# First version: a fused pre-LN block (GQA attention with RoPE, then a ternary SwiGLU FFN) on five hand-synchronised engines

A Trainium2 kernel in raw Bass, reviewed for correctness before it was run.

## The reference

~~~python
import numpy as np
import jax
import jax.numpy as jnp
def _softmax(x, axis=-1):
    return jax.nn.softmax(x, axis=axis)
def _gelu(x):
    return jax.nn.gelu(x, approximate=True)
def _silu(x):
    return jax.nn.silu(x)
def _sigmoid(x):
    return jax.nn.sigmoid(x)
def _layernorm(x, axis=-1, eps=1e-05):
    m = jnp.mean(x, axis=axis, keepdims=True)
    v = jnp.var(x, axis=axis, keepdims=True)
    return (x - m) / jnp.sqrt(v + eps)
def _scatter_add(tgt, idx, src, axis=0):
    return tgt.at[idx].add(src)
def _segment_sum(src, seg, n):
    return jax.ops.segment_sum(src, seg, n)
kernel_name = 'mk_seq_preln_d1_jaxref_r8_1aa4ef'
def setup_inputs(seed: int=0):
    np.random.seed(seed)
    _w = jnp.asarray
    def _L0_attn_setup():
        import jax, jax.numpy as jnp
        import numpy as np
        B, S, D = (2, 256, 256)
        N_HEADS, N_KV_HEADS = (16, 4)
        HEAD_DIM = D // N_HEADS
        def _apply_rope(xh, positions):
            Dh = xh.shape[-1]
            half = Dh // 2
            freqs = 1.0 / 10000.0 ** (jnp.arange(half, dtype=jnp.float32) / half)
            angles = positions[:, None].astype(jnp.float32) * freqs[None, :]
            cos, sin = (jnp.cos(angles), jnp.sin(angles))
            xp = xh.reshape(*xh.shape[:-1], half, 2)
            x0, x1 = (xp[..., 0], xp[..., 1])
            r0 = x0 * cos - x1 * sin
            r1 = x0 * sin + x1 * cos
            return jnp.stack([r0, r1], axis=-1).reshape(xh.shape)
        key = jax.random.key(seed)
        ks = jax.random.split(key, 5)
        x = jax.random.normal(ks[0], (B, S, D), dtype=jnp.float32)
        W_q = jax.random.normal(ks[1], (D, D), dtype=jnp.float32) * 0.02
        W_k = jax.random.normal(ks[2], (D, N_KV_HEADS * HEAD_DIM), dtype=jnp.float32) * 0.02
        W_v = jax.random.normal(ks[3], (D, N_KV_HEADS * HEAD_DIM), dtype=jnp.float32) * 0.02
        W_o = jax.random.normal(ks[4], (D, D), dtype=jnp.float32) * 0.02
        return {'x': x, 'W_q': W_q, 'W_k': W_k, 'W_v': W_v, 'W_o': W_o}
    _L0_attn_in = _L0_attn_setup()
    def _L0_ffn_setup():
        import jax, jax.numpy as jnp
        import numpy as np
        D_MODEL = 256
        HIDDEN = int(2 * D_MODEL * 4 / 3)
        def ternary_quant(w):
            s = jnp.mean(jnp.abs(w))
            q = jnp.clip(jnp.round(w / s), -1.0, 1.0) * s
            return w + jax.lax.stop_gradient(q - w)
        key = jax.random.key(seed)
        k0, k1, k2, k3 = jax.random.split(key, 4)
        x = jax.random.normal(k0, (4, 512, D_MODEL), dtype=jnp.float32)
        std_in = 1.0 / np.sqrt(D_MODEL)
        std_h = 1.0 / np.sqrt(HIDDEN)
        w1 = jax.random.uniform(k1, (HIDDEN, D_MODEL), jnp.float32, -std_in, std_in)
        w3 = jax.random.uniform(k2, (HIDDEN, D_MODEL), jnp.float32, -std_in, std_in)
        w2 = jax.random.uniform(k3, (D_MODEL, HIDDEN), jnp.float32, -std_h, std_h)
        return {'x': x, 'w1': w1, 'w3': w3, 'w2': w2}
    _L0_ffn_in = _L0_ffn_setup()
    _d = {'L0_attn_x': _L0_attn_in['x'], 'L0_attn_W_q': _L0_attn_in['W_q'], 'L0_attn_W_k': _L0_attn_in['W_k'], 'L0_attn_W_v': _L0_attn_in['W_v'], 'L0_attn_W_o': _L0_attn_in['W_o'], 'L0_ffn_w1': _L0_ffn_in['w1'], 'L0_ffn_w3': _L0_ffn_in['w3'], 'L0_ffn_w2': _L0_ffn_in['w2']}
    _x0 = _d['L0_attn_x']
    _d['L0_attn_x'] = jax.random.normal(jax.random.fold_in(jax.random.key(seed), 1), (4, 256, 256), dtype=_x0.dtype)
    del _x0
    return _d
def reference(L0_attn_x, L0_attn_W_q, L0_attn_W_k, L0_attn_W_v, L0_attn_W_o, L0_ffn_w1, L0_ffn_w3, L0_ffn_w2):
    def _L0_attn_ref(x, W_q, W_k, W_v, W_o):
        import jax, jax.numpy as jnp
        import numpy as np
        B, S, D = (2, 256, 256)
        N_HEADS, N_KV_HEADS = (16, 4)
        HEAD_DIM = D // N_HEADS
        def _apply_rope(xh, positions):
            Dh = xh.shape[-1]
            half = Dh // 2
            freqs = 1.0 / 10000.0 ** (jnp.arange(half, dtype=jnp.float32) / half)
            angles = positions[:, None].astype(jnp.float32) * freqs[None, :]
            cos, sin = (jnp.cos(angles), jnp.sin(angles))
            xp = xh.reshape(*xh.shape[:-1], half, 2)
            x0, x1 = (xp[..., 0], xp[..., 1])
            r0 = x0 * cos - x1 * sin
            r1 = x0 * sin + x1 * cos
            return jnp.stack([r0, r1], axis=-1).reshape(xh.shape)
        b, s, d = x.shape
        positions = jnp.arange(s)
        rep = N_HEADS // N_KV_HEADS
        Q = (x @ W_q).reshape(b, s, N_HEADS, HEAD_DIM).transpose(0, 2, 1, 3)
        K = (x @ W_k).reshape(b, s, N_KV_HEADS, HEAD_DIM).transpose(0, 2, 1, 3)
        V = (x @ W_v).reshape(b, s, N_KV_HEADS, HEAD_DIM).transpose(0, 2, 1, 3)
        Qr = _apply_rope(Q, positions)
        K_rep = jnp.tile(K, (1, rep, 1, 1))
        V_rep = jnp.tile(V, (1, rep, 1, 1))
        Kr = _apply_rope(K_rep, positions)
        scores = jnp.einsum('bhqd,bhkd->bhqk', Qr, Kr) / HEAD_DIM ** 0.5
        weights = jax.nn.softmax(scores, axis=-1)
        out = jnp.einsum('bhqk,bhkd->bhqd', weights, V_rep)
        out = out.transpose(0, 2, 1, 3).reshape(b, s, d)
        return out @ W_o
    def _L0_ffn_ref(x, w1, w3, w2):
        import jax, jax.numpy as jnp
        import numpy as np
        D_MODEL = 256
        HIDDEN = int(2 * D_MODEL * 4 / 3)
        def ternary_quant(w):
            s = jnp.mean(jnp.abs(w))
            q = jnp.clip(jnp.round(w / s), -1.0, 1.0) * s
            return w + jax.lax.stop_gradient(q - w)
        w1q = ternary_quant(w1)
        w3q = ternary_quant(w3)
        w2q = ternary_quant(w2)
        h1 = jnp.einsum('bsd,hd->bsh', x, w1q)
        h3 = jnp.einsum('bsd,hd->bsh', x, w3q)
        g = jax.nn.silu(h1) * h3
        return jnp.einsum('bsh,dh->bsd', g, w2q)
    x = L0_attn_x
    x = x + _L0_attn_ref(_layernorm(x, axis=-1), L0_attn_W_q, L0_attn_W_k, L0_attn_W_v, L0_attn_W_o)
    x = x + _L0_ffn_ref(_layernorm(x, axis=-1), L0_ffn_w1, L0_ffn_w3, L0_ffn_w2)
    return x
_drawn_inputs = setup_inputs
def setup_inputs(seed=0):
    import zlib
    import numpy as np
    out = dict(_drawn_inputs(seed))
    spreads = {}
    factors = {'L0_attn_W_q': 8.0,
     'L0_attn_W_k': 8.0,
     'L0_attn_W_v': 8.0,
     'L0_attn_W_o': 8.0,
     'L0_ffn_w1': 6.838,
     'L0_ffn_w3': 6.662,
     'L0_ffn_w2': 6.673}
    for name, (base, spread) in spreads.items():
        noise = np.random.default_rng([zlib.crc32(name.encode()), seed]).standard_normal(out[name].shape)
        drawn = base * np.exp(spread * noise) if base else spread * noise
        out[name] = jnp.asarray(drawn.astype(out[name].dtype))
    for name, factor in factors.items():
        out[name] = (out[name] * factor).astype(out[name].dtype)
    return out
~~~

## The kernel

A first version; none has passed the check yet.

The kernel runs the whole layer in one program. LayerNorm, QKV, rotary embedding and softmax attention are pipelined over four batches, and a ternary-weight gated FFN follows over two groups of 512 tokens. Near-fp32 scores come from bf16 matmuls: each q and k is split into three bf16 parts stacked over 96 contraction rows, and three further rows carry the negated row maximum. The FFN uses exact ternary fp16 weights against high and low fp16 halves of the activations, with the scales folded into one factor at the end. Every cross-engine dependency is ordered by a counting semaphore that has a single producer.

~~~python
from contextlib import ExitStack
import numpy as np
import concourse.bass as bass
from concourse import mybir
F32 = mybir.dt.float32
BF16 = mybir.dt.bfloat16
F16 = mybir.dt.float16
ALU = mybir.AluOpType
ACT = mybir.ActivationFunctionType
AX = mybir.AxisListType
P = 128
NB, S, D = 4, 256, 256
NT = NB * S // P
HD, NKV, REP = 16, 4, 4
NH = NKV * REP
NQK = NH + NKV
QKV = D + 2 * NKV * HD
KC = D // P
HID = int(2 * D * 4 / 3)
CH = 6
HC = 114
HP = CH * HC
LAST = HID - (CH - 1) * HC
SLOT = 6 * HD
MROW = 3
EPS = 1e-5
GT = 512
NG = NB * S // GT
W3SHIFT = 2.0 ** -6
VW = 32
def build(nc, x, wqkv, wo, w1, w3, w2, consts, out):
    ctx = ExitStack()
    with ctx:
        def sb(name, shape, dt=F32):
            return ctx.enter_context(nc.sbuf_tensor(name, shape, dt))
        def sem(name):
            return ctx.enter_context(nc.semaphore(name))
        x_sb = sb("x_sb", [P, NT, D])
        x1 = sb("x1", [P, NT, D])
        wqkv_sb = sb("wqkv_sb", [P, KC, QKV])
        wo_sb = sb("wo_sb", [P, KC, D])
        cst = sb("cst", [P, P + 4 * HD])
        id32 = cst[:, 0:P]
        cos = cst[:, P:P + 2 * HD].rearrange("p (q d) -> p q d", q=2)
        sin = cst[:, P + 2 * HD:P + 4 * HD].rearrange("p (q d) -> p q d", q=2)
        idb = sb("idb", [P, P], BF16)
        idh = sb("idh", [P, P], F16)
        ones = sb("ones", [P, P])
        mhalf = sb("mhalf", [P, 2])
        st1 = sb("st1", [P, NT, 6])
        mv1 = sb("mv1", [P, NT, 2])
        rs1 = sb("rs1", [P, NT, 2])
        hn = sb("hn", [P, NT, D])
        hT = sb("hT", [P, 2, KC, P])
        ra = sb("ra", [P, 4, NQK * HD])
        rb = sb("rb", [P, 4, NQK * HD])
        rq = sb("rq", [P, 4, NQK * HD])
        r1 = sb("r1", [P, 4, NQK * HD])
        part = sb("part", [P, 4, NQK, 6, HD], BF16)
        vst = sb("vst", [P, NT, NKV, VW])
        qs = sb("qs", [P, 2, NH, S], BF16)
        ks = sb("ks", [P, 2, NKV, S], BF16)
        nmx = sb("nmx", [P, 2, NH])
        nmr = sb("nmr", [P, 2, NH])
        nms = sb("nms", [P, 2, MROW, NH], BF16)
        nmT = sb("nmT", [MROW * NH, 2, S], BF16)
        pt = sb("pt", [P, 3, REP, S])
        ot = sb("ot", [P, NKV, S])
        rden = sb("rden", [P, 2, NH])
        on = sb("on", [P, 2, REP, NKV, HD])
        oT = sb("oT", [P, 2, KC, P])
        st2 = sb("st2", [P, NT, 6])
        mv2 = sb("mv2", [P, NT, 2])
        rs2 = sb("rs2", [P, NT, 2])
        h2 = sb("h2", [P, 2, D])
        h2T = sb("h2T", [P, 2, KC, NB * S], F16)
        w1n = sb("w1n", [HC, CH, D])
        w3n = sb("w3n", [HC, CH, D])
        w2n = sb("w2n", [P, KC, HP])
        tern = sb("tern", [P, 3, CH * D], F16)
        tpos = sb("tpos", [P, CH * D], F16)
        wabs = sb("wabs", [P, CH * D], BF16)
        wsum = sb("wsum", [P, 3])
        scl = sb("scl", [P, 3])
        thr = sb("thr", [P, 3])
        nthr = sb("nthr", [P, 3])
        sgate = sb("sgate", [P, 1])
        sout = sb("sout", [P, 2])
        w1T = sb("w1T", [P, KC, HP], F16)
        w3T = sb("w3T", [P, KC, HP], F16)
        w2T = sb("w2T", [HC, CH, D], F16)
        u = sb("u", [HC, 2, GT])
        uv = sb("uv", [HC, 2, GT])
        g = sb("g", [HC, 2, GT])
        gT = sb("gT", [HC, 2, CH, GT], F16)
        y = sb("y", [P, 2, D])
        ps = ctx.enter_context(nc.psum_tensor("ps", [P, 8, 512], F32))
        def bank(i, n=512):
            return ps[:, i, 0:n]
        in_x = [sem(f"in_x{b}") for b in range(NB)]
        in_cst, in_wqkv, in_wo = sem("in_cst"), sem("in_wqkv"), sem("in_wo")
        in_w = [sem(f"in_w{i}") for i in range(3)]
        pool_init, dve_pad, idents = sem("pool_init"), sem("dve_pad"), sem("idents")
        dve_step, pool_step, act_step = sem("dve_step"), sem("pool_step"), sem("act_step")
        var1, rstd1, normed1 = sem("var1"), sem("rstd1"), sem("normed1")
        hT_psum, hT_ready, qkv_psum = sem("hT_psum"), sem("hT_ready"), sem("qkv_psum")
        rope_prod, v_ready, roped = sem("rope_prod"), sem("v_ready"), sem("roped")
        p0k_ready, p1k_ready = sem("p0k_ready"), sem("p1k_ready")
        p0_ready, r1_ready, p1_ready, parts_ready = sem("p0_ready"), sem("r1_ready"), sem("p1_ready"), sem("parts_ready")
        stack_psum, stack_act, stack_dve = sem("stack_psum"), sem("stack_act"), sem("stack_dve")
        max_psum, max_done, nms_ready = sem("max_psum"), sem("max_done"), sem("nms_ready")
        nmT_psum, nmT_ready, mrows = sem("nmT_psum"), sem("nmT_ready"), sem("mrows")
        score_psum, exp_done, pv_done = sem("score_psum"), sem("exp_done"), sem("pv_done")
        ot_ready, o_psum, on_ready = sem("ot_ready"), sem("o_psum"), sem("on_ready")
        oT_psum, oT_ready, wo_psum, x1_ready = sem("oT_psum"), sem("oT_ready"), sem("wo_psum"), sem("x1_ready")
        var2, rstd2, h2_ready, h2T_psum = sem("var2"), sem("rstd2"), sem("h2_ready"), sem("h2T_psum")
        h2hi, h2lo = sem("h2hi"), sem("h2lo")
        wsum_ready, wtot_psum, scale_ready, tern_ready = sem("wsum_ready"), sem("wtot_psum"), sem("scale_ready"), sem("tern_ready")
        wT_psum, wT_ready = sem("wT_psum"), sem("wT_ready")
        up_psum, tanh_done, g_ready, ghi, glo = sem("up_psum"), sem("tanh_done"), sem("g_ready"), sem("ghi"), sem("glo")
        down_psum, y_ready, stored = sem("down_psum"), sem("y_ready"), sem("stored")
        block = ctx.enter_context(nc.Block())
        @block.sync
        def _(sp):
            def load_x(b):
                sp.dma_start(x_sb[:, 2 * b:2 * b + 2, :],
                             x[b].rearrange("(t p) d -> p t d", p=P)).then_inc(in_x[b], 16)
            load_x(0)
            sp.dma_start(cst[:, :], consts).then_inc(in_cst, 16)
            for i, w in enumerate(wqkv):
                n0 = (0, D, D + NKV * HD)[i]
                sp.dma_start(wqkv_sb[:, :, n0:n0 + w.shape[1]],
                             w.rearrange("(k p) n -> p k n", p=P)).then_inc(in_wqkv, 16)
            for b in range(1, NB):
                load_x(b)
            sp.dma_start(wo_sb[:, :, :], wo.rearrange("(k p) n -> p k n", p=P)).then_inc(in_wo, 16)
            sp.wait_ge(dve_pad, 3)
            for i, (w, wn) in enumerate(((w1, w1n), (w3, w3n))):
                sp.dma_start(wn[:, 0:CH - 1, :],
                             w[0:(CH - 1) * HC, :].rearrange("(c p) d -> p c d", p=HC)).then_inc(in_w[i], 16)
                sp.dma_start(wn[0:LAST, CH - 1, :], w[(CH - 1) * HC:HID, :]).then_inc(in_w[i], 16)
            sp.dma_start(w2n[:, :, 0:HID], w2.rearrange("(k p) h -> p k h", p=P)).then_inc(in_w[2], 16)
            def max_rows(b):
                sp.wait_ge(nmT_ready, b + 1)
                for m in range(MROW):
                    sp.dma_start(qs[SLOT + m:SLOT + m + 1, b % 2, :, :],
                                 nmT[m * NH:(m + 1) * NH, b % 2, :]).then_inc(mrows, 16)
            for b in range(NB):
                max_rows(b)
            for t in range(NT):
                sp.wait_ge(y_ready, t + 1)
                sp.dma_start(out[t // 2, (t % 2) * P:(t % 2 + 1) * P, :], y[:, t % 2, :]).then_inc(stored, 16)
            sp.wait_ge(stored, 16 * NT)
        @block.gpsimd
        def _(pool):
            for n, (dst, value) in enumerate(((mhalf[:, :], -0.5), (vst[:, :, :, :], 0.0),
                                              (vst[:, :, :, HD:HD + 1], 1.0),
                                              (ks[SLOT:SLOT + MROW, :, :, :], 1.0), (ones[:, :], 1.0))):
                nc.gpsimd.memset(dst, value).then_inc(pool_init, 1)
                pool.wait_ge(pool_init, n + 1)
            steps = [0]
            def chain(ins):
                steps[0] += 1
                ins.then_inc(pool_step, 1)
                pool.wait_ge(pool_step, steps[0])
            def rsqrt(rs, var, b):
                sl = slice(2 * b, 2 * b + 2)
                chain(nc.gpsimd.tensor_scalar(rs[:, sl, 0], var[:, sl, 1], EPS, None, ALU.add))
                return nc.gpsimd.tensor_tensor(rs[:, sl, 1], rs[:, sl, 0], mhalf[:, :], ALU.pow)
            def rsqrt1(b):
                pool.wait_ge(var1, b + 1)
                rsqrt(rs1, mv1, b).then_inc(rstd1, 1)
            def rsqrt2(b):
                pool.wait_ge(var2, b + 1)
                rsqrt(rs2, mv2, b).then_inc(rstd2, 1)
            def split(t):
                i = t % 4
                q, k = part[:, i, 0:NH], part[:, i, NH:NQK]
                heads = lambda a: a[:, i].rearrange("p (h d) -> p h d", d=HD)
                pool.wait_ge(rope_prod, t + 1)
                nc.gpsimd.tensor_tensor(rq[:, i], ra[:, i], rb[:, i], ALU.add).then_inc(roped, 1)
                pool.wait_ge(roped, t + 1)
                nc.gpsimd.tensor_copy(k[:, :, 1:6:2, :], heads(rq)[:, NH:NQK].unsqueeze(2).broadcast_to([P, NKV, 3, HD])
                                      ).then_inc(p0k_ready, 1)
                pool.wait_ge(p0k_ready, t + 1)
                pool.wait_ge(p0_ready, t + 1)
                nc.gpsimd.tensor_tensor(heads(r1), heads(rq), part[:, i, :, 1, :], ALU.subtract).then_inc(r1_ready, 1)
                pool.wait_ge(r1_ready, t + 1)
                nc.gpsimd.tensor_copy(k[:, :, 0:5:4, :], heads(r1)[:, NH:NQK].unsqueeze(2).broadcast_to([P, NKV, 2, HD])
                                      ).then_inc(p1k_ready, 1)
                pool.wait_ge(p1k_ready, t + 1)
                nc.gpsimd.tensor_tensor(k[:, :, 2, :], heads(r1)[:, NH:NQK], k[:, :, 4, :], ALU.subtract
                                        ).then_inc(parts_ready, 1)
                pool.wait_ge(p1_ready, t + 1)
                nc.gpsimd.tensor_tensor(q[:, :, 5, :], heads(r1)[:, 0:NH], q[:, :, 4, :], ALU.subtract
                                        ).then_inc(parts_ready, 1)
            rsqrt1(0)
            rsqrt1(1)
            split(0)
            split(1)
            rsqrt1(2)
            rsqrt1(3)
            split(2)
            split(3)
            for b in range(NB):
                if b >= 1:
                    rsqrt2(b - 1)
                if b + 2 < NB:
                    split(2 * b + 4)
                    split(2 * b + 5)
            rsqrt2(NB - 1)
        @block.scalar
        def _(act):
            act.wait_ge(in_cst, 16)
            nc.scalar.activation(idb[:, :], id32, ACT.Copy).then_inc(idents, 1)
            nc.scalar.activation(idh[:, :], id32, ACT.Copy).then_inc(idents, 1)
            def evac_hT(t):
                act.wait_ge(hT_psum, t + 1)
                nc.scalar.activation(hT[:, t % 2].rearrange("p k n -> p (k n)"), bank(2 + t % 2, D), ACT.Copy).then_inc(hT_ready, 1)
            def evac_v(t):
                act.wait_ge(qkv_psum, t + 1)
                act.wait_ge(rope_prod, t + 1)
                if t == 0:
                    act.wait_ge(pool_init, 3)
                nc.scalar.activation(vst[:, t, :, 0:HD],
                                     bank(6 + t % 2)[:, NQK * HD:QKV].rearrange("p (k d) -> p k d", d=HD),
                                     ACT.Copy).then_inc(v_ready, 1)
            def split0(t):
                act.wait_ge(roped, t + 1)
                src = rq[:, t % 4, 0:NH * HD].rearrange("p (h d) -> p h d", d=HD).unsqueeze(2)
                nc.scalar.activation(part[:, t % 4, 0:NH, 0:3, :], src.broadcast_to([P, NH, 3, HD]),
                                     ACT.Copy).then_inc(p0_ready, 1)
            def split1(t):
                act.wait_ge(r1_ready, t + 1)
                src = r1[:, t % 4, 0:NH * HD].rearrange("p (h d) -> p h d", d=HD).unsqueeze(2)
                nc.scalar.activation(part[:, t % 4, 0:NH, 3:5, :], src.broadcast_to([P, NH, 2, HD]),
                                     ACT.Copy).then_inc(p1_ready, 1)
            def evac_q(b, i):
                act.wait_ge(stack_psum, 5 * b + i + 1)
                half, qt = i % 2, i // 2
                nc.scalar.activation(qs[0:SLOT, b % 2, 8 * half:8 * half + 8, qt * P:(qt + 1) * P],
                                     ps[0:SLOT, i, :].bitcast(BF16).rearrange("p (h n) -> p h n", n=P),
                                     ACT.Copy).then_inc(stack_act, 1)
            def evac_oT(b, qt):
                act.wait_ge(oT_psum, 2 * b + qt + 1)
                nc.scalar.activation(oT[:, qt].rearrange("p k n -> p (k n)"), bank(4 + qt, D), ACT.Copy).then_inc(oT_ready, 1)
            def evac_ot(b, half):
                act.wait_ge(pv_done, 8 * b + 4 * half + 4)
                if b >= 1 and half == 0:
                    act.wait_ge(o_psum, 2 * b)
                nc.scalar.activation(ot[:, 2 * half:2 * half + 2, :].rearrange("p k s -> p (k s)"),
                                     bank(6), ACT.Copy).then_inc(ot_ready, 1)
            def exps(b, v):
                n = 8 * b + v
                act.wait_ge(score_psum, n + 1)
                if n >= 3:
                    act.wait_ge(pv_done, n - 2)
                src = ps[:, 2 * (n % 2):2 * (n % 2) + 2, :].rearrange("p a s -> p (a s)")
                nc.scalar.activation(pt[:, n % 3].rearrange("p r s -> p (r s)"), src, ACT.Exp,
                                     scale=float(HD) ** -0.5).then_inc(exp_done, 1)
            def split_h2(b, qt):
                t = 2 * b + qt
                act.wait_ge(h2T_psum, t + 1)
                nc.scalar.activation(h2T[:, 0, :, t * P:(t + 1) * P],
                                     bank(7, D).rearrange("p (k n) -> p k n", k=KC), ACT.Copy).then_inc(h2hi, 1)
            def weight_sums():
                for i, wn in enumerate((w1n, w3n, w2n)):
                    n = HC if i < 2 else P
                    act.wait_ge(in_w[i], 32 if i < 2 else 16)
                    if i == 0:
                        act.wait_ge(dve_pad, 5)
                    else:
                        act.wait_ge(act_step, i)
                    src = wn[:, :, :].rearrange("p c d -> p (c d)")
                    m = src.shape[1]
                    nc.scalar.activation(wabs[0:n, 0:m], src, ACT.Abs,
                                         accum_out=wsum[0:n, i:i + 1]).then_inc(act_step, 1)
                act.wait_ge(act_step, 3)
                nc.scalar.activation(idh[:, :], idb[:, :], ACT.Copy).then_inc(wsum_ready, 1)
            evac_hT(0)
            evac_hT(1)
            for t in range(2):
                evac_v(t)
                split0(t)
                split1(t)
            evac_hT(2)
            evac_hT(3)
            evac_q(0, 0)
            evac_q(0, 2)
            for t in range(2, 4):
                evac_v(t)
                split0(t)
                split1(t)
            evac_q(1, 0)
            evac_q(1, 2)
            weight_sums()
            for b in range(NB):
                t = 2 * b + 4
                if t < NT:
                    evac_hT(t)
                    evac_hT(t + 1)
                if b >= 1:
                    evac_oT(b - 1, 0)
                    evac_oT(b - 1, 1)
                for v in range(8):
                    exps(b, v)
                    if t < NT:
                        if v == 0:
                            evac_v(t)
                        if v == 1:
                            evac_v(t + 1)
                            split0(t)
                        if v == 2:
                            split1(t)
                        if v == 3:
                            split0(t + 1)
                        if v == 5:
                            split1(t + 1)
                    if v == 4:
                        evac_ot(b, 0)
                    if b >= 1 and v == 5:
                        split_h2(b - 1, 0)
                    if b >= 1 and v == 7:
                        split_h2(b - 1, 1)
                evac_ot(b, 1)
                if b + 2 < NB:
                    evac_q(b + 2, 0)
                    evac_q(b + 2, 2)
            evac_oT(NB - 1, 0)
            evac_oT(NB - 1, 1)
            for i in range(6):
                act.wait_ge(wT_psum, i + 1)
                k = i % 2
                if i < 4:
                    dst = (w1T, w3T)[i // 2][:, k, :]
                    src = bank(4 + k).bitcast(F16)[:, 0:HP]
                    nc.scalar.activation(dst, src, ACT.Copy, scale=1.0 if i < 2 else W3SHIFT).then_inc(wT_ready, 1)
                else:
                    dst = w2T[:, :, k * P:(k + 1) * P]
                    src = ps[0:HC, 4 + k, :].bitcast(F16)[:, 0:CH * P].rearrange("p (c n) -> p c n", c=CH)
                    nc.scalar.activation(dst, src, ACT.Copy).then_inc(wT_ready, 1)
            split_h2(NB - 1, 0)
            split_h2(NB - 1, 1)
            for gi in range(NG):
                for c in range(CH + 1):
                    n = gi * CH + c
                    if c < CH:
                        act.wait_ge(up_psum, n + 1)
                        if n == 0:
                            act.wait_ge(scale_ready, 2)
                        if n >= 2:
                            act.wait_ge(g_ready, n - 1)
                        nc.scalar.activation(u[:, n % 2, :], ps[0:HC, 2 * (n % 2), :], ACT.Tanh,
                                             scale=sgate[0:HC, :]).then_inc(tanh_done, 1)
                    if c >= 1:
                        m = n - 1
                        act.wait_ge(g_ready, m + 1)
                        if gi >= 1:
                            act.wait_ge(down_psum, 4 * gi)
                        nc.scalar.activation(gT[:, 0, c - 1, :], g[:, m % 2, :], ACT.Copy).then_inc(ghi, 1)
        @block.vector
        def _(dve):
            nc.vector.memset(w1n[96:HC, CH - 1, :], 0.0).then_inc(dve_pad, 1)
            nc.vector.memset(w3n[96:HC, CH - 1, :], 0.0).then_inc(dve_pad, 1)
            nc.vector.memset(w2n[:, :, HID:HP], 0.0).then_inc(dve_pad, 1)
            nc.vector.memset(wsum[:, :], 0.0).then_inc(dve_pad, 1)
            nc.vector.memset(scl[:, :], 0.0).then_inc(dve_pad, 1)
            steps = [0]
            def chain(ins):
                steps[0] += 1
                ins.then_inc(dve_step, 1)
                dve.wait_ge(dve_step, steps[0])
            def stats(src, st, mv, b, signal):
                for qt in range(2):
                    ins = nc.vector.bn_stats(st[:, 2 * b + qt, :], src[:, 2 * b + qt, :])
                    ins.then_inc(dve_step, 1)
                    steps[0] += 1
                dve.wait_ge(dve_step, steps[0])
                for qt in range(2):
                    last = nc.vector.bn_aggr(mv[:, 2 * b + qt, :], st[:, 2 * b + qt, :])
                    if qt == 0:
                        last.then_inc(dve_step, 1)
                        steps[0] += 1
                last.then_inc(signal, 1)
            def norm1(b):
                dve.wait_ge(rstd1, b + 1)
                for qt in range(2):
                    t = 2 * b + qt
                    nc.vector.tensor_scalar(hn[:, t, :], x_sb[:, t, :], mv1[:, t, 0:1], rs1[:, t, 1:2],
                                            ALU.subtract, ALU.mult).then_inc(normed1, 1)
            def rope(t):
                i, qt = t % 4, t % 2
                if t == 0:
                    dve.wait_ge(in_cst, 16)
                dve.wait_ge(qkv_psum, t + 1)
                qk = bank(6 + t % 2)[:, 0:NQK * HD].rearrange("p (h f e) -> p h f e", f=HD // 2, e=2)
                c = cos[:, qt].unsqueeze(1).broadcast_to([P, NQK, HD])
                s = sin[:, qt].rearrange("p (f e) -> p f e", e=2).unsqueeze(1).broadcast_to([P, NQK, HD // 2, 2])
                nc.vector.tensor_tensor(ra[:, i].rearrange("p (h d) -> p h d", d=HD),
                                        bank(6 + t % 2)[:, 0:NQK * HD].rearrange("p (h d) -> p h d", d=HD), c,
                                        ALU.mult)
                nc.vector.tensor_tensor(rb[:, i].rearrange("p (h f e) -> p h f e", f=HD // 2, e=2), qk[:, :, :, ::-1], s,
                                        ALU.mult).then_inc(rope_prod, 1)
            def evac_q(b, i):
                dve.wait_ge(stack_psum, 5 * b + i + 1)
                half, qt = i % 2, i // 2
                nc.vector.tensor_copy(qs[0:SLOT, b % 2, 8 * half:8 * half + 8, qt * P:(qt + 1) * P],
                                      ps[0:SLOT, i, :].bitcast(BF16).rearrange("p (h n) -> p h n", n=P)
                                      ).then_inc(stack_dve, 1)
            def evac_k(b):
                dve.wait_ge(stack_psum, 5 * b + 5)
                nc.vector.tensor_copy(ks[0:SLOT, b % 2, :, :].rearrange("p k s -> p (k s)"),
                                      ps[0:SLOT, 7, :].bitcast(BF16)).then_inc(stack_dve, 1)
            def row_max(b, w):
                qt, kv, rp = w // 8, (w // 2) % 4, w % 2
                dve.wait_ge(max_psum, 16 * b + w + 1)
                if w == 0 and b >= 1:
                    dve.wait_ge(nms_ready, b)
                nc.vector.tensor_reduce(nmx[:, qt, 2 * rp * NKV + kv:(2 * rp + 1) * NKV + kv + 1:NKV],
                                        bank(4 + w % 2).rearrange("p (r s) -> p r s", r=2),
                                        axis=AX.X, op=ALU.max, negate=True).then_inc(max_done, 1)
            def split_max(b):
                dve.wait_ge(max_done, 16 * b + 16)
                if b >= 1:
                    dve.wait_ge(nmT_psum, b)
                chain(nc.vector.tensor_copy(nms[:, :, 0, :], nmx[:, :, :]))
                chain(nc.vector.tensor_tensor(nmr[:, :, :], nmx[:, :, :], nms[:, :, 0, :], ALU.subtract))
                chain(nc.vector.tensor_copy(nms[:, :, 1, :], nmr[:, :, :]))
                nc.vector.tensor_tensor(nms[:, :, 2, :], nmr[:, :, :], nms[:, :, 1, :],
                                        ALU.subtract).then_inc(nms_ready, 1)
            def evac_max(b):
                dve.wait_ge(nmT_psum, b + 1)
                if b >= 2:
                    dve.wait_ge(mrows, 16 * MROW * (b - 1))
                nc.vector.tensor_copy(nmT[:, b % 2, :], ps[0:MROW * NH, 5, 0:S // 2].bitcast(BF16)).then_inc(nmT_ready, 1)
            def normalise(b, qt):
                dve.wait_ge(o_psum, 2 * b + qt + 1)
                if b >= 1:
                    dve.wait_ge(oT_psum, 2 * b - 1 + qt)
                o = bank(qt).rearrange("p (k r c) -> p k r c", k=NKV, r=REP)
                rd = rden[:, qt].rearrange("p (k r) -> p k r", k=NKV)
                chain(nc.vector.reciprocal(rd, o[:, :, :, HD]))
                nc.vector.tensor_tensor(on[:, qt].rearrange("p r k d -> p k r d"), o[:, :, :, 0:HD],
                                        rd.unsqueeze(3).broadcast_to([P, NKV, REP, HD]),
                                        ALU.mult).then_inc(on_ready, 1)
            def residual(b, qt):
                t = 2 * b + qt
                dve.wait_ge(wo_psum, t + 1)
                nc.vector.tensor_tensor(x1[:, t, :], x_sb[:, t, :], bank(4 + qt, D), ALU.add).then_inc(x1_ready, 1)
            def norm2(b):
                dve.wait_ge(rstd2, b + 1)
                for qt in range(2):
                    t = 2 * b + qt
                    if b >= 1:
                        dve.wait_ge(h2T_psum, t - 1)
                    nc.vector.tensor_scalar(h2[:, qt, :], x1[:, t, :], mv2[:, t, 0:1], rs2[:, t, 1:2],
                                            ALU.subtract, ALU.mult).then_inc(h2_ready, 1)
            def split_h2(b, qt):
                t = 2 * b + qt
                dve.wait_ge(h2hi, t + 1)
                sl = slice(t * P, (t + 1) * P)
                nc.vector.tensor_tensor(h2T[:, 1, :, sl], bank(7, D).rearrange("p (k n) -> p k n", k=KC),
                                        h2T[:, 0, :, sl], ALU.subtract).then_inc(h2lo, 1)
            def layer_norm2_stats(b):
                dve.wait_ge(x1_ready, 2 * b + 2)
                stats(x1, st2, mv2, b, var2)
            for b in range(2):
                dve.wait_ge(in_x[b], 16)
                stats(x_sb, st1, mv1, b, var1)
                norm1(b)
            rope(0)
            rope(1)
            for b in range(2, NB):
                dve.wait_ge(in_x[b], 16)
                stats(x_sb, st1, mv1, b, var1)
            evac_q(0, 1)
            evac_q(0, 3)
            evac_k(0)
            rope(2)
            rope(3)
            norm1(2)
            norm1(3)
            for w in range(16):
                row_max(0, w)
                if w == 9:
                    evac_q(1, 1)
                    evac_q(1, 3)
                    evac_k(1)
            split_max(0)
            evac_max(0)
            for b in range(NB):
                t = 2 * b + 4
                if b >= 1:
                    normalise(b - 1, 0)
                    normalise(b - 1, 1)
                if t < NT:
                    rope(t)
                    rope(t + 1)
                if b >= 1:
                    residual(b - 1, 0)
                    residual(b - 1, 1)
                    layer_norm2_stats(b - 1)
                for v in range(8):
                    if b + 1 < NB:
                        row_max(b + 1, 2 * v)
                        row_max(b + 1, 2 * v + 1)
                    if b >= 1 and v == 0:
                        norm2(b - 1)
                    if b >= 1 and v == 6:
                        split_h2(b - 1, 0)
                    if b >= 1 and v == 7:
                        split_h2(b - 1, 1)
                if b + 1 < NB:
                    split_max(b + 1)
                if b + 2 < NB:
                    evac_q(b + 2, 1)
                    evac_q(b + 2, 3)
                    evac_k(b + 2)
                if b + 1 < NB:
                    evac_max(b + 1)
                if b == NB - 1:
                    dve.wait_ge(wtot_psum, 1)
                    chain(nc.vector.tensor_scalar(scl[:, :], bank(4, 3), 1.0 / (HID * D), None, ALU.mult))
                    nc.vector.tensor_scalar(thr[:, :], scl[:, :], 0.5, None, ALU.mult)
                    nc.vector.tensor_scalar(nthr[:, :], scl[:, :], -0.5, None, ALU.mult)
                    nc.vector.tensor_scalar(sgate[:, :], scl[:, 0:1], -0.5, None, ALU.mult).then_inc(scale_ready, 1)
                    chain(nc.vector.tensor_tensor(sout[:, 0:1], scl[:, 0:1], scl[:, 1:2], ALU.mult))
                    nc.vector.scalar_tensor_tensor(sout[:, 1:2], sout[:, 0:1], -0.5 / W3SHIFT, scl[:, 2:3],
                                                   ALU.mult, ALU.mult).then_inc(scale_ready, 1)
                    for i, wn in enumerate((w1n, w3n, w2n)):
                        n = HC if i < 2 else P
                        src = wn[:, :, :].rearrange("p c d -> p (c d)")
                        m = src.shape[1]
                        chain(nc.vector.tensor_scalar(tpos[0:n, 0:m], src, thr[0:n, i:i + 1], None, ALU.is_gt))
                        nc.vector.scalar_tensor_tensor(tern[0:n, i, 0:m], src, nthr[0:n, i:i + 1], tpos[0:n, 0:m],
                                                       ALU.is_lt, ALU.subtract).then_inc(tern_ready, 1)
                        dve.wait_ge(tern_ready, i + 1)
            b = NB - 1
            normalise(b, 0)
            normalise(b, 1)
            residual(b, 0)
            residual(b, 1)
            layer_norm2_stats(b)
            norm2(b)
            split_h2(b, 0)
            split_h2(b, 1)
            def gate(n):
                yb = 2 * (n % 2)
                dve.wait_ge(tanh_done, n + 1)
                if n >= 2:
                    dve.wait_ge(glo, n - 1)
                chain(nc.vector.scalar_tensor_tensor(uv[:, n % 2, :], u[:, n % 2, :], 1.0, ps[0:HC, yb, :],
                                                     ALU.add, ALU.mult))
                nc.vector.tensor_tensor(g[:, n % 2, :], uv[:, n % 2, :], ps[0:HC, yb + 1, :],
                                        ALU.mult).then_inc(g_ready, 1)
            def gate_lo(n):
                gi, c = n // CH, n % CH
                dve.wait_ge(ghi, n + 1)
                nc.vector.tensor_tensor(gT[:, 1, c, :], g[:, n % 2, :], gT[:, 0, c, :],
                                        ALU.subtract).then_inc(glo, 1)
            for gi in range(NG):
                for c in range(CH + 1):
                    n = gi * CH + c
                    if c < CH:
                        gate(n)
                    if c >= 1:
                        gate_lo(n - 1)
                for j in range(GT // P):
                    t = gi * (GT // P) + j
                    dve.wait_ge(down_psum, t + 1)
                    if t >= 2:
                        dve.wait_ge(stored, 16 * (t - 1))
                    nc.vector.scalar_tensor_tensor(y[:, t % 2, :], bank(6 + t % 2, D), sout[:, 1:2], x1[:, t, :],
                                                   ALU.mult, ALU.add).then_inc(y_ready, 1)
        @block.tensor
        def _(pe):
            def tr_h(t):
                pe.wait_ge(normed1, t + 1)
                if t == 0:
                    pe.wait_ge(in_cst, 16)
                if t >= 2:
                    pe.wait_ge(hT_ready, t - 1)
                for k in range(KC):
                    last = nc.tensor.transpose(bank(2 + t % 2)[:, k * P:(k + 1) * P], hn[:, t, k * P:(k + 1) * P], id32)
                last.then_inc(hT_psum, 1)
            def project(t):
                pe.wait_ge(hT_ready, t + 1)
                if t == 0:
                    pe.wait_ge(in_wqkv, 48)
                if t >= 2:
                    pe.wait_ge(v_ready, t - 1)
                if t >= 3 and t % 2:
                    pe.wait_ge(stack_dve, 3 * (t - 1) // 2)
                for k in range(KC):
                    last = nc.tensor.matmul(bank(6 + t % 2, QKV), hT[:, t % 2, k, :], wqkv_sb[:, k, :],
                                            start=(k == 0), stop=(k == KC - 1))
                last.then_inc(qkv_psum, 1)
            def stack_q(b, i):
                half, qt = i % 2, i // 2
                t = 2 * b + qt
                pe.wait_ge(parts_ready, 2 * t + 2)
                if t == 0:
                    pe.wait_ge(idents, 1)
                dst = ps[0:SLOT, i, :].bitcast(BF16)
                for j in range(8):
                    last = nc.tensor.transpose(dst[:, j * P:(j + 1) * P],
                                               part[:, t % 4, 8 * half + j].rearrange("p s d -> p (s d)"), idb[:, :])
                last.then_inc(stack_psum, 1)
            def stack_k(b):
                dst = ps[0:SLOT, 7, :].bitcast(BF16)
                for kv in range(NKV):
                    for kt in range(2):
                        j = 2 * kv + kt
                        last = nc.tensor.transpose(dst[:, j * P:(j + 1) * P],
                                                   part[:, (2 * b + kt) % 4, NH + kv].rearrange("p s d -> p (s d)"), idb[:, :])
                last.then_inc(stack_psum, 1)
            def max_scores(b, w):
                qt, kv, rp = w // 8, (w // 2) % 4, w % 2
                n = 16 * b + w
                if w == 0:
                    pe.wait_ge(stack_act, 2 * b + 2)
                    pe.wait_ge(stack_dve, 3 * b + 3)
                if w == 0 and b >= 1:
                    pe.wait_ge(nmT_ready, b)
                if w == 0 and b >= 2:
                    pe.wait_ge(x1_ready, 2 * (b - 1))
                if n >= 2:
                    pe.wait_ge(max_done, n - 1)
                for r in range(2):
                    last = nc.tensor.matmul(bank(4 + w % 2)[:, r * S:(r + 1) * S],
                                            qs[0:SLOT, b % 2, (2 * rp + r) * NKV + kv, qt * P:(qt + 1) * P],
                                            ks[0:SLOT, b % 2, kv, :], start=True, stop=True)
                last.then_inc(max_psum, 1)
            def scores(b, v):
                n, kv, kt = 8 * b + v, v // 2, v % 2
                if v == 0:
                    pe.wait_ge(mrows, 16 * MROW * (b + 1))
                    pe.wait_ge(pool_init, 4)
                if v == 0:
                    pe.wait_ge(stack_act, 2 * min(b + 2, NB))
                    pe.wait_ge(stack_dve, 3 * min(b + 2, NB) - 1)
                    pe.wait_ge(hT_ready, min(2 * b + 6, NT))
                    if b >= 1:
                        pe.wait_ge(on_ready, 2 * b)
                if n >= 2:
                    pe.wait_ge(exp_done, n - 1)
                for h in range(2):
                    last = nc.tensor.matmul(bank(2 * (n % 2) + h), ks[0:SLOT + MROW, b % 2, kv, kt * P:(kt + 1) * P],
                                            qs[0:SLOT + MROW, b % 2, 2 * h * NKV + kv:(2 * h + 1) * NKV + kv + 1:NKV, :],
                                            start=True, stop=True)
                last.then_inc(score_psum, 1)
            def pv(b, v):
                n, kv, kt = 8 * b + v, v // 2, v % 2
                pe.wait_ge(exp_done, n + 1)
                if v == 0:
                    pe.wait_ge(v_ready, min(2 * b + 5, NT))
                    if b >= 1:
                        pe.wait_ge(ot_ready, 2 * b)
                if v == 4:
                    pe.wait_ge(ot_ready, 2 * b + 1)
                for r in range(REP):
                    last = nc.tensor.matmul(ps[VW * r:VW * (r + 1), 6, (kv % 2) * S:(kv % 2 + 1) * S],
                                            vst[:, 2 * b + kt, kv, :], pt[:, n % 3, r, :],
                                            start=(kt == 0), stop=(kt == 1))
                last.then_inc(pv_done, 1)
            def tr_max(b):
                pe.wait_ge(nms_ready, b + 1)
                dst = ps[0:MROW * NH, 5, 0:S // 2].bitcast(BF16)
                for qt in range(2):
                    last = nc.tensor.transpose(dst[:, qt * P:(qt + 1) * P], nms[:, qt].rearrange("p m h -> p (m h)"), idb[:, :])
                last.then_inc(nmT_psum, 1)
            def tr_o(b, qt):
                if qt == 0:
                    pe.wait_ge(ot_ready, 2 * b + 2)
                    pe.wait_ge(stack_act, 2 * min(b + 3, NB))
                    pe.wait_ge(stack_dve, 3 * min(b + 3, NB) - 1)
                for kv in range(NKV):
                    last = nc.tensor.transpose(bank(qt)[:, kv * P:(kv + 1) * P], ot[:, kv, qt * P:(qt + 1) * P], id32)
                last.then_inc(o_psum, 1)
            def tr_on(b, qt):
                pe.wait_ge(on_ready, 2 * b + qt + 1)
                if b + 1 < NB:
                    pe.wait_ge(max_done, 16 * (b + 2))
                    pe.wait_ge(nmT_ready, b + 2)
                o = on[:, qt].rearrange("p r k d -> p (r k d)")
                for k in range(KC):
                    last = nc.tensor.transpose(bank(4 + qt)[:, k * P:(k + 1) * P], o[:, k * P:(k + 1) * P], id32)
                last.then_inc(oT_psum, 1)
            def out_proj(b, qt):
                pe.wait_ge(oT_ready, 2 * b + qt + 1)
                if b == 0 and qt == 0:
                    pe.wait_ge(in_wo, 16)
                for k in range(KC):
                    last = nc.tensor.matmul(bank(4 + qt, D), oT[:, qt, k, :], wo_sb[:, k, :],
                                            start=(k == 0), stop=(k == KC - 1))
                last.then_inc(wo_psum, 1)
            def tr_h2(b, qt):
                pe.wait_ge(h2_ready, 2 * b + qt + 1)
                for k in range(KC):
                    last = nc.tensor.transpose(bank(7)[:, k * P:(k + 1) * P], h2[:, qt, k * P:(k + 1) * P], id32)
                last.then_inc(h2T_psum, 1)
            tr_h(0)
            tr_h(1)
            project(0)
            project(1)
            tr_h(2)
            tr_h(3)
            stack_q(0, 0)
            stack_q(0, 1)
            pe.wait_ge(hT_ready, 4)
            stack_q(0, 2)
            stack_q(0, 3)
            pe.wait_ge(v_ready, 2)
            stack_k(0)
            project(2)
            project(3)
            for w in range(16):
                max_scores(0, w)
                if w == 7:
                    for i in range(4):
                        stack_q(1, i)
                    pe.wait_ge(v_ready, 4)
                    stack_k(1)
            tr_max(0)
            for b in range(NB):
                t = 2 * b + 4
                if b >= 1:
                    tr_o(b - 1, 0)
                    tr_o(b - 1, 1)
                if t < NT:
                    pe.wait_ge(stack_act, 2 * (b + 2))
                    pe.wait_ge(stack_dve, 3 * (b + 2) - 1)
                    tr_h(t)
                    tr_h(t + 1)
                if b >= 1:
                    tr_on(b - 1, 0)
                    tr_on(b - 1, 1)
                if t < NT:
                    if b >= 1:
                        pe.wait_ge(ot_ready, 2 * b)
                    project(t)
                    project(t + 1)
                if b >= 1:
                    out_proj(b - 1, 0)
                    out_proj(b - 1, 1)
                for v in range(8):
                    scores(b, v)
                    if b + 1 < NB:
                        max_scores(b + 1, 2 * v)
                        max_scores(b + 1, 2 * v + 1)
                    if v >= 1:
                        pv(b, v - 1)
                    if b >= 1 and v == 3:
                        pe.wait_ge(v_ready, min(2 * b + 6, NT))
                        pe.wait_ge(stack_dve, 3 * min(b + 2, NB))
                        if b >= 2:
                            pe.wait_ge(h2lo, 2 * b - 2)
                        tr_h2(b - 1, 0)
                    if b >= 1 and v == 6:
                        pe.wait_ge(h2lo, 2 * b - 1)
                        tr_h2(b - 1, 1)
                pv(b, 7)
                if b + 2 < NB:
                    pe.wait_ge(exp_done, 8 * b + 8)
                    for i in range(4):
                        stack_q(b + 2, i)
                    if b >= 1:
                        pe.wait_ge(h2lo, 2 * b)
                    else:
                        pe.wait_ge(v_ready, 6)
                    stack_k(b + 2)
                if b + 1 < NB:
                    tr_max(b + 1)
                if b == NB - 1:
                    pe.wait_ge(wsum_ready, 1)
                    pe.wait_ge(pool_init, 5)
                    pe.wait_ge(x1_ready, 2 * b)
                    nc.tensor.matmul(bank(4, 3), ones[:, :], wsum[:, :], start=True, stop=True).then_inc(wtot_psum, 1)
            b = NB - 1
            tr_o(b, 0)
            tr_o(b, 1)
            tr_on(b, 0)
            tr_on(b, 1)
            out_proj(b, 0)
            out_proj(b, 1)
            pe.wait_ge(x1_ready, 2 * NB)
            pe.wait_ge(idents, 2)
            for i in range(6):
                k, w = i % 2, i // 2
                pe.wait_ge(tern_ready, w + 1)
                if i >= 2:
                    pe.wait_ge(wT_ready, i - 1)
                for c in range(CH):
                    if w < 2:
                        src = tern[0:HC, w, c * D + k * P:c * D + (k + 1) * P]
                        last = nc.tensor.transpose(bank(4 + k).bitcast(F16)[:, c * HC:(c + 1) * HC], src, idh[0:HC, 0:HC])
                    else:
                        src = tern[:, 2, k * HP + c * HC:k * HP + (c + 1) * HC]
                        last = nc.tensor.transpose(ps[0:HC, 4 + k, :].bitcast(F16)[:, c * P:(c + 1) * P], src, idh[:, :])
                last.then_inc(wT_psum, 1)
            pe.wait_ge(h2lo, 2 * NB - 2)
            tr_h2(b, 0)
            pe.wait_ge(h2lo, 2 * NB - 1)
            tr_h2(b, 1)
            def up(n):
                gi, c = n // CH, n % CH
                yb = 2 * (n % 2)
                if c == 0:
                    pe.wait_ge(h2lo, (gi + 1) * (GT // P))
                if n == 0:
                    pe.wait_ge(wT_ready, 4)
                    pe.wait_ge(on_ready, 2 * NB)
                if n >= 2:
                    pe.wait_ge(g_ready, n - 1)
                for m, wT in enumerate((w1T, w3T)):
                    for i in range(2 * KC):
                        k, part_ = i // 2, i % 2
                        last = nc.tensor.matmul(ps[0:HC, yb + m, :], wT[:, k, c * HC:(c + 1) * HC],
                                                h2T[:, part_, k, gi * GT:(gi + 1) * GT],
                                                start=(i == 0), stop=(i == 2 * KC - 1))
                last.then_inc(up_psum, 1)
            def down(gi, j):
                t = gi * (GT // P) + j
                if j == 0:
                    pe.wait_ge(glo, CH * (gi + 1))
                if t == 0:
                    pe.wait_ge(wT_ready, 6)
                    pe.wait_ge(h2lo, 2 * NB)
                if t >= 2:
                    pe.wait_ge(y_ready, t - 1)
                for c in range(CH):
                    for h in range(2):
                        last = nc.tensor.matmul(bank(6 + t % 2, D), gT[:, h, c, j * P:(j + 1) * P], w2T[:, c, :],
                                                start=(c == 0 and h == 0), stop=(c == CH - 1 and h == 1))
                last.then_inc(down_psum, 1)
            for gi in range(NG):
                for c in range(CH):
                    up(gi * CH + c)
                for j in range(GT // P):
                    down(gi, j)
_W = ("L0_attn_W_q", "L0_attn_W_k", "L0_attn_W_v", "L0_attn_W_o", "L0_ffn_w1", "L0_ffn_w3", "L0_ffn_w2")
def _constants():
    half = HD // 2
    freq = (np.float32(1.0) / np.float32(10000.0) ** (np.arange(half, dtype=np.float32) / np.float32(half))).astype(np.float32)
    ang = np.arange(S, dtype=np.float32)[:, None] * freq[None, :]
    c, s = np.cos(ang).astype(np.float32), np.sin(ang).astype(np.float32)
    cos = np.repeat(c, 2, axis=1)
    sin = np.stack([-s, s], axis=-1).reshape(S, HD)
    tiles = [a.reshape(2, P, HD).transpose(1, 0, 2).reshape(P, 2 * HD) for a in (cos, sin)]
    return np.ascontiguousarray(np.concatenate([np.eye(P, dtype=np.float32), *tiles], axis=1))
def kernel(**inputs):
    import concourse.bacc as bacc
    from concourse.bass_utils import run_bass_kernel_spmd
    nc = bacc.Bacc("TRN2", target_bir_lowering=False, num_devices=1)
    arrays = {"x": np.ascontiguousarray(inputs["L0_attn_x"]), "consts": _constants()}
    for name in _W:
        arrays[name] = np.ascontiguousarray(inputs[name])
    aps = {n: nc.dram_tensor(n, a.shape, mybir.dt.from_np(a.dtype), kind="ExternalInput").ap() for n, a in arrays.items()}
    out = nc.dram_tensor("out", (NB, S, D), F32, kind="ExternalOutput").ap()
    w = [aps[n] for n in _W]
    build(nc, aps["x"], w[0:3], w[3], w[4], w[5], w[6], aps["consts"], out)
    r = run_bass_kernel_spmd(nc, [arrays], core_ids=[0])
    return r.results[0]["out"]
~~~

## The check

The check is the build for the chip, then a run in the instruction-level simulator with its race detector on. The run must end, and the outputs must be finite and agree with the reference within bounds. The ways it can end:

A. it passes
B. a data race: two accesses to the same memory (SBUF, PSUM or DRAM) that nothing orders, a PSUM bank conflict among them
C. a semaphore race: a wait that different increments can meet, or an increment or clear that is not ordered with a wait and can change what the wait sees
D. deadlock or hang: instructions wait on each other for ever, whether the build finds the cycle, the simulator stops, or the run times out
E. NaN or inf turns up in an output or on the way
F. wrong values: finite, but they differ from the reference by more than the check allows
G. a read of memory that was never written or still holds another tile's data, or an access out of bounds
H. the build refuses the kernel: no space, an operand or instruction that the hardware rules do not allow, or a check of the builder such as low-precision accumulation
I. the chip stops the program with an error

## The review, before the run

**Space.** SBUF adds up to about 191 KiB per partition, against roughly 208 KiB usable. PSUM is exactly eight banks.

**PSUM banks.**
- Banks 0-3 hold `stack_q`, `tr_h` (2, 3), `tr_o` (0, 1), `scores` and `up`. Reuse is covered by `stack_act`, `stack_dve`, `hT_ready`, `on_ready`, `exp_done` and, between `up` chunks, `g_ready`. For b=3 the last scores are released by `exp_done` 24, which `pv(2,7)` waited for.
- Banks 4 and 5 hold `max_scores`, `tr_max`, `tr_on`, `out_proj`, the `wtot` matmul and the ternary weight transposes. `max_done n-1`, `nmT_ready` and `x1_ready 2*(b-1)` order their reuse by `max_scores`. The `wtot` matmul waits for `x1_ready` 6.
- Bank 6: `pv(b,0)` waits for `v_ready 2b+5` and `ot_ready 2b`. `pv(b,4)` waits for `ot_ready 2b+1`.
- Bank 7: `stack_k`, odd `project` and `tr_h2` are separated by `stack_dve`, `v_ready` and `h2lo`.
- Accumulation groups in one bank and quadrant never interleave. The second `start` in bank 6 comes after the first half's group has closed.

**Counts and deadlock.**
- `stack_psum` rises 5 per batch, `stack_act` 2, `stack_dve` 3 and `parts_ready` 2 per tile; every wait matches.
- At v=6 PE waits for `h2lo 2b-1`. DVE supplies it after row_max 12 and 13, whose matmuls PE has already issued. ACT supplied `h2hi` at v=5.
- The FFN loop closes: `up(n)` needs `gate(n-2)`, and `gate_lo(n)` needs the ACT copy that follows `tanh(n+1)`, or for the last chunk of a group the copy that comes before the next group's first `tanh`. No cycle found.

**Buffers.**
- `qs` and `ks` are rewritten only after `stack_psum` of batch b+2, which PE issues after `scores(b,7)`.
- `part`, `rq` and `r1` are four deep and released through stack → DVE → `rope_prod` → Pool.
- `pt` has three slots, with `pv_done n-2`. The `gT` rewrite waits for `down_psum` 4.

**DMA semaphores.**
- `in_x[b]`, `in_w[i]` and `in_wqkv` are waited at their full totals.
- `mrows` is shared by all batches. Batch b+1's DMAs cannot start until PE has seen 48*(b+1), so each of its waits belongs to a fixed set of DMAs.
- `stored` is different. SP issues store t after `sp.wait_ge(y_ready, t + 1)` with no wait on the previous store. All stores do `.then_inc(stored, 16)`. DVE reuses a slot after `dve.wait_ge(stored, 16 * (t - 1))`.
- At t=2 stores 0 and 1 may both be in flight, so 32 increments are pending against a wait for 16. Eight engine completions from each store would satisfy it while store 0 still reads `y[:, 0, :]`. At t=3 the wait is 32, with up to 48 issued.
- The Trainium skill, "DMA: Bandwidth & Descriptors", describes this case: an intermediate count on a semaphore shared by two in-flight DMAs does not show which one landed, and each in-flight slot needs its own semaphore. Being on one SP queue does not repair the count. Nothing else in the code orders store t-2 before the write of `y[:, t % 2]`. A semaphore per `t % 2` would close it.

**Uninitialised reads.** Pad rows 112-113 and columns 682-683 are zeroed before use. `wsum` is cleared, `vst` is fully set, and `ks` rows 96-98 are set to one.

**Numerics.** Slot pairing gives q0k0, q0k1, q0k2, q1k0, q1k1 and q2k0. Head h uses kv h % 4, as `jnp.tile` requires. The negated ternary signs and `-0.5 / W3SHIFT` cancel correctly. `g` stays in the low hundreds, safe for fp16.

**Build doubts.** `qk[:, :, :, ::-1]` uses a negative step. The row DMA pairs [1,16,256] with [16,256]. The score matmul pairs a [99,2,256] operand with a 512-column output. `pv` writes at partition 96. "TensorE: Matmul & The Clock Gate" in the Trainium skill lists 96 as a legal start. The other forms look expressible, but nothing shown proves that the builder takes them.

**Least trust:** the `stored` wait in the final DVE loop.

Chances: A 33%, B 9%, C 39%, D 3%, E 1%, F 4%, G 2%, H 8%, I 1%.

Forecast: C

## The result

The version failed with a semaphore race.

~~~text
SemaphoreRace: DVE (I-1021) waits for semaphore $169 stored >= 16, which can be met by SP (I-84) (incremented it to 16) and also by SP (I-86) (incremented it to 32): on hardware the wait may pass after either.
~~~

## The repair

A later version passed the same check. Against the failing version:

~~~diff
--- before.py
+++ after.py
@@ -118,7 +118,7 @@
         wsum_ready, wtot_psum, scale_ready, tern_ready = sem("wsum_ready"), sem("wtot_psum"), sem("scale_ready"), sem("tern_ready")
         wT_psum, wT_ready = sem("wT_psum"), sem("wT_ready")
         up_psum, tanh_done, g_ready, ghi, glo = sem("up_psum"), sem("tanh_done"), sem("g_ready"), sem("ghi"), sem("glo")
-        down_psum, y_ready, stored = sem("down_psum"), sem("y_ready"), sem("stored")
+        down_psum, y_ready, stored = sem("down_psum"), sem("y_ready"), [sem(f"stored{i}") for i in range(2)]
         block = ctx.enter_context(nc.Block())
         @block.sync
         def _(sp):
@@ -149,8 +149,9 @@
                 max_rows(b)
             for t in range(NT):
                 sp.wait_ge(y_ready, t + 1)
-                sp.dma_start(out[t // 2, (t % 2) * P:(t % 2 + 1) * P, :], y[:, t % 2, :]).then_inc(stored, 16)
-            sp.wait_ge(stored, 16 * NT)
+                sp.dma_start(out[t // 2, (t % 2) * P:(t % 2 + 1) * P, :], y[:, t % 2, :]).then_inc(stored[t % 2], 16)
+            for i in range(2):
+                sp.wait_ge(stored[i], 16 * (NT // 2))
         @block.gpsimd
         def _(pool):
             for n, (dst, value) in enumerate(((mhalf[:, :], -0.5), (vst[:, :, :, :], 0.0),
@@ -569,7 +570,7 @@
                     t = gi * (GT // P) + j
                     dve.wait_ge(down_psum, t + 1)
                     if t >= 2:
-                        dve.wait_ge(stored, 16 * (t - 1))
+                        dve.wait_ge(stored[t % 2], 16 * (t // 2))
                     nc.vector.scalar_tensor_tensor(y[:, t % 2, :], bank(6 + t % 2, D), sout[:, 1:2], x1[:, t, :],
                                                    ALU.mult, ALU.add).then_inc(y_ready, 1)
         @block.tensor
~~~

## Why

The fault is one counting semaphore, `stored`, shared by two output DMAs that can be in flight together, with a wait for less than the sum of their increments.

Three places make it. SP issues each store after `sp.wait_ge(y_ready, t + 1)` alone, with no wait on the store before it. Every store signals the same counter through `.then_inc(stored, 16)`. DVE reuses a slot of the two-slot buffer `y` after `dve.wait_ge(stored, 16 * (t - 1))`.

**The arithmetic of the message.** The threshold is `16 * (t - 1)`, so the value 16 belongs to t = 2 only. With GT // P = 4, that is gi = 0, j = 2. Events before that wait:

1. DVE writes `y[:, 0, :]` at t = 0 and `y_ready` becomes 1. SP may issue store 0.
2. DVE writes `y[:, 1, :]` at t = 1 and `y_ready` becomes 2. SP may issue store 1. Nothing here asks whether store 0 has finished.
3. DVE reaches t = 2, is about to write `y[:, 0, :]` again, and waits for `stored` >= 16.

At step 3 up to 32 increments are on their way to a wait for 16. The two SP instructions in the message, the ones that brought the count to 16 and to 32, are therefore stores 0 and 1. The wait is meant to say that store 0 is done, but store 1's increments can help to meet it.

The same holds for every later trip. DVE waits for 16 * (t - 1) while up to t stores, 16 * t increments, have been issued, so one store too many is always able to contribute. The tool printed the first case only; whether it would have named the others is not shown.

**The repair.** It makes `stored` a list of two semaphores, has store t signal `stored[t % 2]`, and has DVE wait on `stored[t % 2]` for `16 * (t // 2)`. At trip t, the earlier stores on that semaphore are t - 2, t - 4 and so on, which is exactly t // 2 of them. For t = 2 that is store 0; for t = 7 it is stores 1, 3 and 5, a threshold of 48.

The next store on the same semaphore is store t itself. SP issues it only after `y_ready` t + 1, which DVE signals after this very wait. So each wait asks for the full total issued so far on its semaphore, and at most one store per semaphore is in flight. That is a cure, because the wait now proves that the slot's last reader has finished.

The closing loop, `sp.wait_ge(stored[i], 16 * (NT // 2))`, only follows the change: 64 on each of two semaphores replaces 128 on one. The old final wait asked for the full total and was sound. Every changed line belongs to the repair.

**A contrast within the kernel.** `mrows` is also shared across batches, was left alone, and passed. There the next batch's row DMAs wait for `nmT_ready` b + 2. That follows `tr_max(b + 1)`, which PE issues after `scores(b, 0)` has waited for `16 * MROW * (b + 1)`. The earlier increments have all arrived before later ones can start.

Making SP wait for each store before the next would also give the wait a single meaning, at the cost of overlap; not run. The message does not show that `y` was in fact overwritten early in the simulated run.

## On a chip

It could do harm on a chip: DVE's write at t = 2 could land in `y[:, 0, :]` while store 0 is still reading it, leaving wrong values in output rows 0-127 of batch 0. This rests on the Trainium skill, "DMA: Bandwidth & Descriptors", which says each engine adds its own +1 and reports stale data on trn2 in one test program where two DMAs in flight shared a semaphore. This kernel was not run on a chip, so how often it would happen is not known.

## The review in hindsight

The forecast was right, and for the right cause. The deciding step was to count issued increments against the threshold instead of only checking that totals match: "At t=2 stores 0 and 1 may both be in flight, so 32 increments are pending against a wait for 16." The tool's message names the same threshold and the same two counts.

The review also separated `stored` from `mrows` by asking whether later DMAs can start before the earlier total has been seen. That test was sound, since `mrows` stayed as it was and the later version passed. The fix it proposed, "A semaphore per `t % 2` would close it", is the one that was made.

The builder doubts about the negative step, the row DMA shapes and the score operands are settled by the later pass, where those lines are unchanged. Neither run contradicts a step of the reasoning. The chances were cautious: A stood at 33% against 39% for C, although no line had been found that orders store 0's increments against store 1's.

## What to carry to other kernels

When a multi-slot buffer is drained by DMAs, list at each reuse wait every DMA on that semaphore that may already have been issued. If their increments add up to more than the threshold, and nothing holds a later DMA back until the earlier total has been waited for, the wait does not say which transfer finished, even when a single queue issues them all in order. Give each slot its own semaphore and check that each wait asks for the full total issued on it so far. For a shared DMA semaphore, check whether the next group of DMAs can start before someone has waited for the earlier total; with `mrows` here the next batch's cannot.
